# A change to a kernel

A Trainium2 kernel in raw Bass. Each change is traced through the code before it is run; then its result is given, and at the end why.

## The inputs

From the reference program:

~~~python
kernel_name = 'mk_adaln_d2_jaxref_r8_c1f089'
~~~

The reference program's inputs, by name, type and shape:

~~~text
L0_attn_x: float32 [4, 1024, 128]
L0_attn_Wq: float32 [128, 128]
L0_attn_Wk: float32 [128, 128]
L0_attn_Wv: float32 [128, 128]
L0_attn_Wo: float32 [128, 128]
L0_attn_bo: float32 [128]
L0_attn_rel_emb: float32 [32, 16]
L0_ffn_Wg: float32 [8, 128]
L0_ffn_W1: float32 [8, 256, 128]
L0_ffn_b1: float32 [8, 256]
L0_ffn_A1: float32 [8, 16, 128]
L0_ffn_B1: float32 [8, 256, 16]
L0_ffn_W2: float32 [8, 128, 256]
L0_ffn_b2: float32 [8, 128]
L0_ffn_A2: float32 [8, 16, 256]
L0_ffn_B2: float32 [8, 128, 16]
L0_ffn_W3: float32 [8, 256, 128]
L0_ffn_b3: float32 [8, 256]
L0_ffn_A3: float32 [8, 16, 128]
L0_ffn_B3: float32 [8, 256, 16]
L0_c: float32 [4, 128]
L0_wmod: float32 [128, 768]
L1_attn_Wq: float32 [128, 1024]
L1_attn_Wk: float32 [128, 1024]
L1_attn_Wv: float32 [128, 1024]
L1_attn_Wr: float32 [1024, 128]
L1_ffn_wqkv: float32 [2, 128, 1536]
L1_ffn_q_scale: float32 [2, 64]
L1_ffn_k_scale: float32 [2, 64]
L1_ffn_wo: float32 [2, 512, 128]
L1_ffn_ln_g: float32 [2, 128]
L1_ffn_ln_b: float32 [2, 128]
L1_ffn_w1: float32 [2, 128, 682]
L1_ffn_b1: float32 [2, 682]
L1_ffn_w2: float32 [2, 341, 128]
L1_ffn_b2: float32 [2, 128]
L1_c: float32 [4, 128]
L1_wmod: float32 [128, 768]
~~~

## The kernel

This version passes the check below. Parts that the changes do not touch are left out, as marked.

~~~python
import math
from contextlib import ExitStack
import numpy as np
import concourse.bass as bass
from concourse import mybir
F32 = mybir.dt.float32
F32R = mybir.dt.float32r
BF16 = mybir.dt.bfloat16
U32 = mybir.dt.uint32
ALU = mybir.AluOpType
ACT = mybir.ActivationFunctionType
AX = mybir.AxisListType.X
ds = bass.ds
P = 128
BATCH, SEQ, DIM = 4, 1024, 128
TOKENS = BATCH * SEQ
TILES = TOKENS // P
TB = SEQ // P
BANK = 512
HEADS = 16
PAIRS = BATCH * HEADS // 2
HI_BITS = 0xFFFFF000
BIG = 1e30
BUCKETS, MAX_DISTANCE = 32, 128
# ... lines 25 to 30 stand in the diff
    n = 255 - np.arange(384)
    exact = BUCKETS // 2
    pos = np.maximum(n, 1).astype(np.float32)
    large = exact + (np.log(pos / exact) / np.float32(math.log(MAX_DISTANCE / exact)) * (BUCKETS - exact)).astype(np.int32)
    bucket = np.where(n < exact, np.maximum(n, 0), np.minimum(large, BUCKETS - 1))
    sel = np.zeros((BUCKETS + 1, 384), np.float32)
    sel[bucket, np.arange(384)] = -1.0
    sel[BUCKETS - 1] += 1.0
    sel[:, n < 0] = 0.0
    sel[BUCKETS, n < 0] = BIG
    return sel
def rotary_tables():
    half = np.arange(0, LDH, 2, dtype=np.float32)
    inv = (1.0 / 10000.0 ** (half / LDH)).astype(np.float32)
# ... lines 45 to 47 left out
    base = ((half + 0.4 * LDH) / (1.4 * LDH)).astype(np.float32)
    power = ((t - SEQ // 2) / float(LWIN // 2)).astype(np.float32)
    s = (base[None, :] ** power[:, None]).astype(np.float32)
    s = np.concatenate([s, s], -1)
    sign = np.where(np.arange(LDH) < LDH // 2, -1.0, 1.0).astype(np.float32)
    c, n = np.cos(f), np.sin(f) * sign
    return np.stack([c * s, n * s, c / s, n / s]).astype(np.float32)
def band_mask():
    d = np.arange(P)[:, None] + P - np.arange(2 * P)[None, :]
    return np.where((d >= 0) & (d <= LWIN), 0.0, BIG).astype(np.float32)
class Chip:
    pass
def allocate(nc, ctx, g):
    def sb(name, shape, dt=F32):
        return ctx.enter_context(nc.sbuf_tensor(name, shape, dt))
    g.x = sb("x", [P, TILES, DIM])
    g.hT = sb("hT", [P, TOKENS])
    g.ident = sb("ident", [P, P])
    g.mod_cols = sb("mod_cols", [P, 2, 6, BATCH])
    g.gate_rows = sb("gate_rows", [P, 2, 2, BATCH, DIM])
    g.ps = ctx.enter_context(nc.psum_tensor("ps", [P, 8, BANK], F32))
# ... lines 69 to 74 left out
def setup(nc, g):
    stage_sems = []
    with ExitStack() as ctx:
        ctx.callback(give_back, nc, stage_sems)
        def sb(name, shape, dt=F32):
            return ctx.enter_context(nc.sbuf_tensor(name, shape, dt))
        def sem(name):
            return kept(nc, stage_sems, name)
        cT = sb("cT", [P, 2, BATCH])
        silu_c = sb("silu_c", [P, 2, BATCH])
# ... lines 85 to 97 left out
        loaded, bias_loaded, rel_one, silu_done, wide, mod_mm, mod_out, bias_out, stored, step = map(sem, (
            "set_loaded", "set_bias_loaded", "set_rel_one", "set_silu", "set_wide", "set_mod_mm",
            "set_mod_out", "set_bias_out", "set_stored", "set_step"))
        with nc.Block() as block:
            @block.sync
            def _(sp):
                sp.dma_start(cT[:], g.cT).then_inc(loaded, 16)
# ... lines 105 to 129 left out
            def _(pe):
# ... lines 131 to 134 left out
                for l in range(2):
                    for j in range(6):
                        col = (l * 6 + j) * BATCH
# ... lines 138 to 182 left out
def norm_modulate(nc, g, layer, which, add_ga_bo=False, shift=False):
    tag = f"n{layer}{which}_"
    stage_sems = []
    with ExitStack() as ctx:
        ctx.callback(give_back, nc, stage_sems)
        def sem(name):
            return kept(nc, stage_sems, tag + name)
# ... lines 190 to 196 left out
        held = sem("held")
        s_cols, c_cols = g.mod_cols[:, layer, 3 * which, :], g.mod_cols[:, layer, 3 * which + 1, :]
        with nc.Block() as block:
# ... lines 200 to 225 left out
            def _(act):
                with act.Fori(0, BATCH) as b:
# ... lines 228 to 230 left out
                    for half in range(2):
                        for rows in (TOP, LOW) if shift else (slice(0, P),):
                            dst = shifted(g.zA, rows, b, half * BANK, BANK) if shift else \
                                g.hT[:, ds(b * SEQ + half * BANK, BANK)]
                            last = act.activation(dst, g.ps[rows, half, :], ACT.Identity, bias=s_cols[rows, ds(b, 1)],
                                                  scale=c_cols[rows, ds(b, 1)])
# ... lines 237 to 247 left out
def split_project(nc, g):
    stage_sems = []
    with ExitStack() as ctx:
        ctx.callback(give_back, nc, stage_sems)
        def sb(name, shape, dt=F32):
            return ctx.enter_context(nc.sbuf_tensor(name, shape, dt))
        def sem(name):
            return kept(nc, stage_sems, name)
# ... lines 256 to 319 left out
        self.rows = 32 if layer == 0 else 64
# ... lines 321 to 346 left out
    def product(self, J, s):
        if s and s - 1 < self.steps(J - 1):
            return J - 1, s - 1
        if s == 0 and self.steps(J - 2) == 8:
            return J - 2, 7
        return None, None
# ... lines 353 to 372 left out
def settle(eng, sem):
    eng.sem_inc(sem, 1)
def turns(eng, plan, turn):
    last = plan.JOBS // 4 - 1
# ... lines 377 to 385 left out
def attention(nc, g, layer):
    plan = Plan(layer)
    tag = f"a{layer}_"
    rows = plan.rows
# ... lines 390 to 393 left out
    with ExitStack() as ctx:
        ctx.callback(give_back, nc, stage_sems)
        def sb(name, shape, dt=F32):
            return ctx.enter_context(nc.sbuf_tensor(tag + name, shape, dt))
        def sem(name):
            return kept(nc, stage_sems, tag + name)
# ... lines 400 to 413 left out
        probs = [sb(f"probs{n}", [P, 2, 4, SEQ]) for n in range(2)]
        turned = [[sb(f"turned{h}{n}", [P, BANK]) for n in range(2)] for h in range(2)]
        plain_min = sb("plain_min", [P, 16])
        row_min = sb("row_min", [P, 16])
        row_sum = sb("row_sum", [P, 2, 8])
        inv_sum = sb("inv_sum", [P, 8])
        inv_wide = sb("inv_wide", [P, 4, 2, 64])
        inv_rows = sb("inv_rows", [P, BANK])
        out_T = sb("out_T", [P, BANK])
# ... lines 423 to 426 left out
        scores_done = sem("scores_done")
        plain_done = sem("plain_done")
        min_done = sem("min_done")
        probs_done = sem("probs_done")
        turn_done = [sem(f"turn_done{h}") for h in range(2)]
        turned_out = [sem(f"turned_out{h}") for h in range(2)]
        product_done = sem("product_done")
        inv_done = sem("inv_done")
        wide_done = sem("wide_done")
        out_done = sem("out_done")
# ... lines 437 to 441 left out
            v_done = sem("v_done")
# ... lines 443 to 448 left out
            v_done = sem("v_done")
        cleared = sem("cleared")
        held = {e: sem("held_" + e) for e in ("dve", "pool", "sp")}
        def unit(u):
            return u // 2, u % 2
        with nc.Block() as block:
# ... lines 455 to 724 left out
            def _(act):
# ... lines 726 to 735 left out
                def turn(it, jj, J):
                    for s in range(8):
                        i, h = unit(s)
                        if 0 <= J - 1 < JOBS and s < plan.steps(J - 1):
                            wait(act, turn_done[1], it, jj, lambda J2: plan.step(J2 - 1) + s + 1)
                            wait(act, product_done, it, jj, lambda J2: plan.step(J2 - 1) + s - 1)
                            off = plan.first(J - 1, s)
                            act.activation(turned[1][s % 2][:, off:], turn_bank[1][:, off:], ACT.Copy)\
                               .then_inc(turned_out[1], 1)
                        if J < JOBS:
                            wait(act, min_done, it, jj, lambda J2: 8 * J2 + s + 1)
                            if s == 0:
                                wait(act, turn_done[1], it, jj, lambda J2: plan.step(J2 - 1))
                                wait(act, inv_done, it, jj, lambda J2: J2 - 1)
                            slot = 8 * (J % 2) + s
                            width = plan.width(J, i)
                            act.activation(probs[J % 2][:, h, i, 0:width], scores_bank(s)[:, 0:width], ACT.Exp,
                                           bias=row_min[:, slot:slot + 1], scale=-1.0,
                                           accum_out=row_sum[:, J % 2, s:s + 1]).then_inc(probs_done, 1)
                        for key in plan.items(J, s):
                            if key[0] == "prep" and key[2] >= 8:
                                wait(act, item_done, it, jj, lambda J2: plan.index["prep", J2 // 2 + 1, key[2]] + 1)
                                copy_v(it, jj, J, key)
                            if key[0] == "r":
                                wait(act, item_done, it, jj, lambda J2: plan.index["r", J2 - 1, 0] + 1)
                                wait(act, out_done, it, jj, lambda J2: J2 - 1)
                                act.activation(inv_rows[:], shared, ACT.Copy).then_inc(item_out, 1)
# ... lines 763 to 766 left out
def experts(nc, g):
# ... lines 768 to 770 left out
    with ExitStack() as ctx:
        ctx.callback(give_back, nc, stage_sems)
        def sb(name, shape, dt=F32):
            return ctx.enter_context(nc.sbuf_tensor("e_" + name, shape, dt))
        def sem(name):
            return kept(nc, stage_sems, "e_" + name)
# ... lines 777 to 784 left out
        b2 = sb("b2", [EXPERTS, DIM])
# ... lines 786 to 803 left out
        loaded, low_done, merged = sem("loaded"), sem("low_done"), sem("merged")
        logit_mm, logit_out, turn_done, route, exp_done, gate_turned, gate_out = map(sem, (
            "logit_mm", "logit_out", "turn_done", "route", "exp_done", "gate_turned", "gate_out"))
        merges = [("13", a, e) for a in range(2) for e in range(0, EXPERTS, 2)] + [("2", 0, e) for e in range(0, EXPERTS, 2)]
        with nc.Block() as block:
# ... lines 809 to 815 left out
            def _(pe):
# ... lines 817 to 827 left out
                for n, (kind, a, e) in enumerate(merges):
                    if n >= 4:
                        pe.wait_ge(merged, n - 3)
                    for j in range(2):
# ... lines 832 to 834 left out
                        else:
                            for m in range(2):
                                col = (2 * j + m) * DIM
# ... lines 838 to 860 left out
            def _(dve):
# ... lines 862 to 879 left out
                wide = [P, TILES, EXPERTS]
# ... lines 881 to 898 left out
        with nc.Block() as block:
# ... lines 900 to 936 left out
            def _(act):
                act.sem_inc(bias_out, 1)
                with act.Fori(0, CHUNKS) as c:
                    for i in range(EM):
                        act.wait_ge(up_done, c * EM + i + 1)
                        act.activation(silu[i % 2][:], g.ps[:, i % 2, :], ACT.Silu, bias=b13[:, 0, i // 2, i % 2:i % 2 + 1])\
                           .then_inc(silu_done, 1)
                        if i == 1:
                            act.wait_ge(bias_mm, c + 2)
                            act.wait_ge(gated_done, c + 1)
                            act.activation(acc[:].rearrange("p t d -> p (t d)"), g.ps[:, 6, :], ACT.Copy).then_inc(bias_out, 1)
            @block.vector
            def _(dve):
                dve.sem_inc(hidden_done, 2)
                dve.sem_inc(acc_done, 2)
                dve.sem_inc(gated_done, 1)
                def accumulate(c, e):
# ... lines 954 to 958 left out
                    for t in range(4):
                        last = dve.scalar_tensor_tensor(
                            acc[:, t, :], g.ps[:, 4 + e % 2, t * DIM:(t + 1) * DIM],
                            gates[:, ds(c * 4 + t, 1), e:e + 1].rearrange("p a e -> p (a e)"), acc[:, t, :], ALU.mult, ALU.add)
                    last.then_inc(acc_done, 1)
                with dve.Fori(0, CHUNKS) as c:
                    for e in range(EXPERTS):
                        for m in range(2):
# ... lines 967 to 969 left out
                            dve.scalar_tensor_tensor(hidden[e % 2][m][:], g.ps[:, 2 + i % 2, :], b13[:, 1, e, m:m + 1],
                                                     silu[i % 2][:], ALU.add, ALU.mult).then_inc(hidden_done, 1)
# ... lines 972 to 975 left out
                    dve.tensor_tensor(gated[:], acc[:], g.gate_rows[:, 0, 1, ds(c // 2, 1), :].to_broadcast([P, 4, DIM]),
                                      ALU.mult).then_inc(gated_done, 1)
                    dve.wait_ge(gated_done, c + 2)
                    rowsx = g.x[:, ds(c * 4, 4), :]
                    dve.tensor_tensor(rowsx, rowsx, gated[:], ALU.add).then_inc(x_done, 1)
def shifted(z, rows, b, t0, n):
    lo = t0 + (1 if rows.start else 0)
    return z[rows, ds(b, 1), ds(lo, n)].rearrange("p a t -> p (a t)")
TOP, LOW = slice(0, 64), slice(64, 128)
def local_attention(nc, g, layer):
    stage_sems = []
    with ExitStack() as ctx:
        ctx.callback(give_back, nc, stage_sems)
        def sb(name, shape, dt=F32):
            return ctx.enter_context(nc.sbuf_tensor(f"t{layer}_{name}", shape, dt))
# ... lines 991 to 1001 stand in the diff
        norm = sb("norm", [P, 16])
        inv_norm = sb("inv_norm", [P, 16])
# ... lines 1004 to 1033 stand in the diff
                for dst, src in ((w[:], g.wqkv[layer]), (wo[:], g.wo[layer]), (rot[:], g.rotary), (mask[:], g.band)):
                    sp.dma_start(dst, src).then_inc(loaded, 16)
                for n, src in enumerate((g.q_scale, g.k_scale)):
# ... lines 1037 to 1208 stand in the diff
                        d, o = slice(32 * h, 32 * h + 32), slice(32 - 32 * h, 64 - 32 * h)
                        last = dve.tensor_tensor(rot[:, :, a, 1, d], rot[:, :, a, 1, d], sc[:, o].unsqueeze(1).to_broadcast([P, TB, 32]), ALU.mult)
                    last = dve.tensor_tensor(rot[:, :, a, 0, :], rot[:, :, a, 0, :], sc.unsqueeze(1).to_broadcast([P, TB, LDH]), ALU.mult)
                last.then_inc(tables, 1)
# ... lines 1213 to 1288 stand in the diff
        ctx.callback(give_back, nc, stage_sems)
        def sb(name, shape, dt=F32):
            return ctx.enter_context(nc.sbuf_tensor(f"m{layer}_{name}", shape, dt))
        def sem(name):
            return kept(nc, stage_sems, f"m{layer}_{name}")
        CHUNKS = TOKENS // BANK
        SIZES = (P, P, LHID - 2 * P)
        w1 = sb("w1", [P, 2 * LHID])
        w1_scaled = sb("w1_scaled", [P, 2 * LHID])
        w2 = sb("w2", [P, 3, DIM])
        b1 = sb("b1", [P, 2, 3])
        cols = sb("cols", [P, 3])
        mean_of = sb("mean_of", [P, P])
        centred = sb("centred", [P, BANK])
        squares = sb("squares", [P, BANK])
# ... lines 1304 to 1309 left out
        loaded, ready, shift_mm, folded = sem("loaded"), sem("ready"), sem("shift_mm"), sem("folded")
        mean_done, centred_done, square_done, var_done, eps_done, std_done, rstd_done, normed_done = map(sem, (
            "mean_done", "centred_done", "square_done", "var_done", "eps_done", "std_done", "rstd_done", "normed_done"))
        up_done, gelu_done, hidden_done, down_done, z_done, held = map(sem, (
            "up_done", "gelu_done", "hidden_done", "down_done", "z_done", "held"))
        def unit_cols(k, j):
            start = k * LHID + j * P
            return slice(start, start + SIZES[j])
        def z_shifted(z, c):
            return z[:, ds(c // 2, 1), ds((c % 2) * BANK, BANK)].rearrange("p a t -> p (a t)")
        with nc.Block() as block:
            @block.sync
            def _(sp):
                for dst, src in ((w1[:], g.mw1[layer]), (w2[:], g.mw2[layer]), (b1[:], g.mb1[layer]), (cols[:], g.mcols[layer])):
                    sp.dma_start(dst, src).then_inc(loaded, 16)
            @block.gpsimd
            def _(pool):
                pool.memset(mean_of[:], 1.0 / DIM).then_inc(ready, 1)
            @block.tensor
            def _(pe):
                def mean(n, c):
                    pe.wait_ge(centred_done, n + 1)
                    pe.matmul(g.ps[:, 0, :], mean_of[:], z_shifted(g.zB, c), start=True, stop=True).then_inc(mean_done, 1)
                def var(n):
                    pe.wait_ge(square_done, n + 1)
                    pe.wait_ge(eps_done, n + 1)
                    pe.matmul(g.ps[:, 1, :], mean_of[:], squares[:], start=True, stop=True).then_inc(var_done, 1)
# ... lines 1337 to 1344 left out
                def down(c, u, j):
                    pe.wait_ge(hidden_done, c * 3 + j + 3)
                    if j == 0:
                        pe.wait_ge(z_done, c + 1)
                    pe.matmul(g.ps[:, 6 + u, :], w2[0:SIZES[j], j, :], hidden[j][0:SIZES[j], :], start=(j == 0),
                              stop=(j == 2)).then_inc(down_done, 1)
                pe.sem_inc(down_done, 3)
                pe.wait_ge(loaded, 64)
                pe.wait_ge(ready, 1)
# ... lines 1354 to 1373 left out
            def _(act):
                def square(n):
                    act.wait_ge(centred_done, n + 2)
                    if not isinstance(n, int):
                        act.wait_ge(var_done, n)
                    act.activation(squares[:], centred[:], ACT.Square).then_inc(square_done, 1)
# ... lines 1380 to 1382 left out
                def gate(c, u, j):
                    i = 3 * u + j
                    act.wait_ge(up_done, c * 3 + j + 1)
                    rows = slice(0, SIZES[j])
# ... lines 1387 to 1399 left out
            def _(dve):
# ... lines 1401 to 1416 left out
                def norm(n, u):
# ... lines 1418 to 1423 left out
                def multiply(c, u, j):
                    i = 3 * u + j
                    rows = slice(0, SIZES[j])
# ... lines 1427 to 1430 left out
                def add(c, u):
                    dve.wait_ge(down_done, c * 3 + 6)
                    for rows in (TOP, LOW):
                        t0 = (c % 2) * BANK
                        last = dve.scalar_tensor_tensor(shifted(g.zA, rows, c // 2, t0, BANK), g.ps[rows, 6 + u, :], cols[rows, 2:3],
                                                        shifted(g.zB, rows, c // 2, t0, BANK), ALU.add, ALU.add)
                    last.then_inc(z_done, 1)
# ... lines 1438 to 1458 left out
        def sem(name):
            return kept(nc, stage_sems, "f_" + name)
# ... lines 1461 to 1492 left out
def program(nc, g, stages=("l0a", "l0f", "l1a", "l1f")):
    with ExitStack() as ctx:
# ... lines 1495 to 1514 left out
        if "l1f" in stages:
            g.zA = ctx.enter_context(nc.sbuf_tensor("zA", [P, BATCH, SEQ + 1], F32))
            g.zB = ctx.enter_context(nc.sbuf_tensor("zB", [P, BATCH, SEQ + 1], F32))
# ... lines 1518 to 1525 left out
def store(nc, g):
    stored = nc.alloc_semaphore("stored")
# ... lines 1528 to 1597 left out
~~~

## The check

Each version is built for the chip and then run in the instruction-level simulator with its race detector on. The run must end, and the outputs must be finite and agree with the reference within bounds. A version can fail by a data race, a semaphore race, a deadlock, NaN or inf, wrong values, a read of memory that it has not written, or a refusal by the build. The simulator fills memory that was never written with NaN and refuses most reads of bytes that still belong to an earlier tile.

## Change 1, to the kernel above

~~~diff
--- before.py
+++ after.py
@@ -25,6 +25,7 @@
 EXPERTS, HIDDEN, RANK = 8, 256, 16
 LDEPTH, LHEADS, LDH, LWIN = 2, 8, 64, 64
 INNER = LHEADS * LDH
+WINDOW = 64
 LHID = int(DIM * 4 * 2 / 3)
 EPS = 1e-5
 def bias_selector():
@@ -991,11 +992,12 @@
         def sem(name):
             return kept(nc, stage_sems, f"t{layer}_{name}")
         G = 4
+        KEYS = P + WINDOW
         w = sb("w", [P, 3 * INNER])
         wo = sb("wo", [P, 4, DIM])
         scale_rows = sb("scale_rows", [P, 2, LDH])
         rot = sb("rot", [P, TB, 2, 2, LDH])
-        mask = sb("mask", [P, 2, 192])
+        mask = sb("mask", [P, 2, KEYS])
         half = sb("half", [P, 16])
         h_tile = [sb(f"h_tile{n}", [P, P]) for n in range(2)]
         squares = sb("squares", [P, 2 * INNER])
@@ -1004,30 +1006,53 @@
         by_cos = sb("by_cos", [P, 16, LDH])
         by_sin = sb("by_sin", [P, 16, LDH])
         rotated = sb("rotated", [P, 16, LDH])
-        q_T = [sb(f"q_T{n}", [P, 4, P]) for n in range(2)]
-        k_T = [sb(f"k_T{n}", [P, 4, P]) for n in range(4)]
-        v = [sb(f"v{n}", [P, INNER]) for n in range(4)]
+        q_T = [[sb(f"q_T{n}{odd}", [P, 4, P]) for odd in range(2)] for n in range(2)]
+        k_ring = sb("k_ring", [P, 4, (TB + 1) * P])
+        v_ring = sb("v_ring", [P, TB + 1, INNER])
         row_min = sb("row_min", [P, 2, G])
-        row_sum = sb("row_sum", [P, 2, 2 * G])
-        inv_sum = sb("inv_sum", [P, 2 * G])
+        row_sum = sb("row_sum", [P, 2, G])
+        inv_sum = sb("inv_sum", [P, 2, G])
         probs = [sb(f"probs{n}", [P, G, 2 * P]) for n in range(2)]
         probs_T = [sb(f"probs_T{n}", [P, 2, BANK]) for n in range(2)]
-        out = sb("out", [P, INNER])
         out_T = sb("out_T", [P, 4, P])
-        loaded, ready, tables = sem("loaded"), sem("ready"), sem("tables")
-        h_done, qkv_done, square_done, v_done, sum_done, rotate_done = map(sem, (
-            "h_done", "qkv_done", "square_done", "v_done", "sum_done", "rotate_done"))
-        root_done, inv_done, pool_step, rotated_done = map(sem, ("root_done", "inv_done", "pool_step", "rotated_done"))
-        scores_done, min_done, probs_done = map(sem, ("scores_done", "min_done", "probs_done"))
-        turn_done, out5, out6 = map(sem, ("turn_done", "out5", "out6"))
-        product_done, norm_out, proj_done, sum_inv, inv_sum_done, held = map(sem, (
-            "product_done", "norm_out", "proj_done", "sum_inv", "inv_sum_done", "held"))
+        h_done = sem("h_done")
+        qkv_done = sem("qkv_done")
+        square_done, v_done = sem("square_done"), sem("v_done")
+        sum_done = sem("sum_done")
+        root_done = sem("root_done")
+        floor_done, inv_done = sem("floor_done"), sem("inv_done")
+        rotate_done = sem("rotate_done")
+        pool_step = sem("pool_step")
+        rotated_done = sem("rotated_done")
+        front_done = sem("front_done")
+        q_out, k_out = sem("q_out"), sem("k_out")
+        proj_done = sem("proj_done")
+        z_done = sem("z_done")
+        scores_done = sem("scores_done")
+        min_done = sem("min_done")
+        probs_done = sem("probs_done")
+        inv_sum_done = sem("inv_sum_done")
+        scaled_done = sem("scaled_done")
+        turn_done = sem("turn_done")
+        turned5, turned6 = sem("turned5"), sem("turned6")
+        product_done = sem("product_done")
+        out_done = sem("out_done")
+        loaded, ready, tables, held = sem("loaded"), sem("ready"), sem("tables"), sem("held")
+        held_dve = sem("held_dve")
         qk_banks = g.ps[:, 0:2, :].rearrange("p a n -> p (a n)")
         heads_of = lambda ap: ap.rearrange("p (h d) -> p h d", d=LDH)
-        G0, BACK, G1, FRONT = range(4)
-        USES = 4 * TB
-        def use(t, k):
-            return 4 * t - 1 + k if t else (0, None, 1, 2)[k]
+        flat = lambda ap: ap.rearrange("p j t -> p (j t)")
+        def reach(eng, sem, count):
+            if not isinstance(count, int) or count > 0:
+                eng.wait_ge(sem, count)
+        def batches(eng, turn):
+            for t in range(TB):
+                turn(0, t)
+            with eng.Fori(1, BATCH) as b:
+                for t in range(TB):
+                    turn(b, t)
+        def exists(b, t, n):
+            return not isinstance(b, int) or t - n >= 0
         with nc.Block() as block:
             @block.sync
             def _(sp):
@@ -1037,172 +1062,266 @@
                     sp.dma_start(scale_rows[:, n, :], src[layer].partition_broadcast(P)).then_inc(loaded, 16)
             @block.gpsimd
             def _(pool):
-                pool.memset(half[:], 0.5)
-                for t in probs + [k_T[3], v[3]]:
-                    last = pool.memset(t[:], 0.0)
-                last.then_inc(ready, 1)
                 def take(b, t):
                     pool.tensor_copy(h_tile[t % 2][:], g.zA[:, ds(b, 1), ds(t * P, P)].rearrange("p a t -> p (a t)"))\
                         .then_inc(h_done, 1)
-                def front(n, nxt, turns_before):
-                    pool.wait_ge(sum_done, n + 1)
+                def front(n):
+                    reach(pool, sum_done, n + 1)
                     settle(pool, held)
                     pool.tensor_tensor(norm[:], norm[:], half[:], ALU.pow).then_inc(root_done, 1)
-                    if nxt is not None:
-                        pool.wait_ge(qkv_done, n + 1)
-                        take(*nxt)
-                    pool.wait_ge(rotate_done, n + 2)
+                    reach(pool, rotate_done, n + 1)
                     settle(pool, held)
-                    if turns_before is not None:
-                        pool.wait_ge(turn_done, turns_before)
-                        settle(pool, held)
+                    reach(pool, front_done, n)
+                    settle(pool, held)
                     pool.tensor_tensor(rotated[:], by_cos[:], by_sin[:], ALU.add).then_inc(pool_step, 1)
-                    pool.wait_ge(pool_step, n + 1)
-                    pool.wait_ge(inv_done, n + 1)
+                    reach(pool, pool_step, n + 1)
+                    settle(pool, held)
+                    reach(pool, inv_done, n + 1)
                     settle(pool, held)
                     pool.tensor_tensor(rotated[:], rotated[:], inv_norm[:].unsqueeze(2).to_broadcast([P, 16, LDH]),
                                        ALU.mult).then_inc(rotated_done, 1)
+                def scale(k, s):
+                    reach(pool, inv_sum_done, k + 1)
+                    settle(pool, held)
+                    pool.tensor_tensor(probs[s][:, :, P - WINDOW:], probs[s][:, :, P - WINDOW:],
+                                       inv_sum[:, s, :].unsqueeze(2).to_broadcast([P, G, KEYS]), ALU.mult)\
+                        .then_inc(scaled_done, 1)
                 take(0, 0)
                 take(0, 1)
-                front(0, (0, 2), None)
-                with pool.Fori(0, BATCH) as b:
-                    for t in range(TB):
-                        b2 = b if t + 3 < TB else (b + 1) % BATCH
-                        front(b * TB + t + 1, (b2, (t + 3) % TB), b * USES + use(t, G0) + 1)
+                pool.memset(half[:], 0.5)
+                for t in probs + [k_ring] + q_T[0] + q_T[1]:
+                    pool.memset(t[:], 0.0)
+                pool.memset(v_ring[:, 0, :], 0.0).then_inc(ready, 1)
+                pool.wait_ge(ready, 1)
+                front(0)
+                pool.wait_ge(qkv_done, 1)
+                take(0, 2)
+                def turn(b, t):
+                    T = b * TB + t
+                    front(T + 1)
+                    scale(2 * T, 0)
+                    reach(pool, qkv_done, T + 2)
+                    ahead = t + 3
+                    take(b if ahead < TB else (b + 1) % BATCH, ahead % TB)
+                    scale(2 * T + 1, 1)
+                batches(pool, turn)
             @block.tensor
             def _(pe):
-                pe.wait_ge(loaded, 96)
-                pe.wait_ge(ready, 1)
-                pe.sem_inc(product_done, 2)
                 def qkv(n, t):
-                    pe.wait_ge(h_done, n + 1)
-                    pe.wait_ge(rotate_done, n + 1)
-                    pe.wait_ge(v_done, n + 1)
-                    pe.wait_ge(square_done, n + 1)
+                    reach(pe, h_done, n + 1)
+                    reach(pe, rotate_done, n)
+                    reach(pe, square_done, n)
                     for a in range(3):
+                        if a == 2:
+                            reach(pe, v_done, n)
+                            reach(pe, z_done, n - 3)
                         mm = pe.matmul(g.ps[:, a, :], h_tile[t % 2][:], w[:, a * INNER:(a + 1) * INNER], start=True, stop=True)
                     mm.then_inc(qkv_done, 1)
-                def scores(b, t, s):
-                    pe.wait_ge(probs_done, b * 2 * TB + 2 * t + s + 1)
-                    pe.wait_ge(out5, b * USES + use(t, G0) + 1)
-                    pe.wait_ge(out6, b * USES + use(t, G0) + 1)
+                def scores(k, t, s):
+                    reach(pe, probs_done, k)
                     for j in range(G):
                         h = s * G + j
-                        r = slice(64 * (h % 2), 64 * (h % 2) + 64)
-                        for prev in range(2):
-                            keys = k_T[(t - 1 + prev) % 4]
-                            col = j // 2 * 2 * P + prev * P
-                            mm = pe.matmul(g.ps[:, 3 + j % 2, col:col + P], q_T[t % 2][r, h // 2, :],
-                                           keys[r, h // 2, :], start=True, stop=True)
+                        mm = pe.matmul(g.ps[:, 3 + j // 2, j % 2 * KEYS:(j % 2 + 1) * KEYS], q_T[t % 2][h % 2][:, h // 2, :],
+                                       k_ring[:, h // 2, t * P + P - WINDOW:(t + 2) * P], start=True, stop=True)
                     mm.then_inc(scores_done, 1)
-                def banks_free(b, t, k):
-                    n = b * USES + use(t, k) + 1
-                    pe.wait_ge(out5, n)
-                    pe.wait_ge(out6, n)
-                def turn(b, t, s):
-                    banks_free(b, t, G0 if s == 0 else G1)
-                    pe.wait_ge(probs_done, b * 2 * TB + 2 * t + s + 2)
+                def turn_probs(k, s):
+                    reach(pe, scaled_done, k + 1)
+                    if s == 0:
+                        reach(pe, turned5, k)
+                        reach(pe, turned6, k)
                     for j in range(G):
-                        for prev in range(2):
-                            col = j * 2 * P + prev * P
-                            mm = pe.transpose(g.ps[:, 5 + col // BANK, col % BANK:col % BANK + P],
-                                              probs[s][:, j, prev * P:(prev + 1) * P], g.ident[:])
+                        for own in range(2):
+                            col = j % 2 * 2 * P + own * P
+                            mm = pe.transpose(g.ps[:, 5 + j // 2, col:col + P], probs[s][:, j, own * P:(own + 1) * P], g.ident[:])
                     mm.then_inc(turn_done, 1)
-                def product(b, t, s):
-                    n = b * USES + use(t, (G0, G1)[s]) + 2
-                    pe.wait_ge(out5, n)
-                    pe.wait_ge(out6, n)
-                    pe.wait_ge(v_done, b * TB + t + 2)
-                    if s == 0:
-                        pe.wait_ge(norm_out, b * TB + t + 1)
-                    for j in range(G):
-                        h = s * G + j
-                        for prev in range(2):
-                            col = j * 2 * P + prev * P
-                            mm = pe.matmul(g.ps[:, 7, h * LDH:(h + 1) * LDH],
-                                           probs_T[s][:, col // BANK, col % BANK:col % BANK + P],
-                                           v[(t - 1 + prev) % 4][:, h * LDH:(h + 1) * LDH], start=(prev == 0), stop=(prev == 1))
+                def product(k, t, s):
+                    reach(pe, turned5, k + 1)
+                    reach(pe, turned6, k + 1)
+                    reach(pe, out_done, k - 1)
+                    for pair in range(2):
+                        for own in range(2):
+                            for odd in range(2):
+                                h = s * G + 2 * pair + odd
+                                col = odd * 2 * P + own * P
+                                mm = pe.matmul(g.ps[64 * odd:64 * odd + 64, 7, h // 2 * P:(h // 2 + 1) * P],
+                                               v_ring[:, t + own, h * LDH:(h + 1) * LDH], probs_T[s][:, pair, col:col + P],
+                                               start=(own == 0), stop=(own == 1), tile_position=(0, 64 * odd))
                     mm.then_inc(product_done, 1)
-                def back(b, t, at_use):
-                    pe.wait_ge(out5, b * USES + at_use + 1)
-                    pe.wait_ge(out6, b * USES + at_use + 1)
-                    pe.wait_ge(norm_out, b * TB + t + 2)
+                def project(n):
+                    reach(pe, out_done, 2 * n + 2)
+                    reach(pe, v_done, n + 4)
                     for j in range(4):
-                        mm = pe.transpose(g.ps[:, 5, j * P:(j + 1) * P], out[:, j * P:(j + 1) * P], g.ident[:])
-                    mm.then_inc(turn_done, 1)
-                    pe.wait_ge(out5, b * USES + at_use + 2)
-                    for j in range(4):
-                        mm = pe.matmul(g.ps[:, 6, 0:P], wo[:, j, :], out_T[:, j, :], start=(j == 0), stop=(j == 3))
+                        mm = pe.matmul(g.ps[:, 2, 0:P], wo[:, j, :], out_T[:, j, :], start=(j == 0), stop=(j == 3))
                     mm.then_inc(proj_done, 1)
-                def front_turn(n, free):
-                    pe.wait_ge(rotated_done, n + 1)
-                    if free is not None:
-                        banks_free(*free)
+                def front_turn(n):
+                    reach(pe, rotated_done, n + 1)
+                    reach(pe, turned5, 2 * n - 1)
+                    reach(pe, turned6, 2 * n - 1)
                     for a in range(2):
                         for j in range(4):
                             mm = pe.transpose(g.ps[:, 5 + a, j * P:(j + 1) * P],
                                               rotated[:, 8 * a + 2 * j:8 * a + 2 * j + 2, :].rearrange("p h d -> p (h d)"),
                                               g.ident[:])
-                    mm.then_inc(turn_done, 1)
+                    mm.then_inc(front_done, 1)
+                def turn(b, t):
+                    T = b * TB + t
+                    scores_at(b, t, 0)
+                    if exists(b, t, 2):
+                        project(T - 2)
+                    if exists(b, t, 1):
+                        turn_probs(2 * T - 1, 1)
+                        product(2 * T - 2, (t - 1) % TB, 0)
+                    qkv(T + 2, t + 2)
+                    scores_at(b, t, 1)
+                    turn_probs(2 * T, 0)
+                    front_turn(T + 1)
+                    if exists(b, t, 1):
+                        product(2 * T - 1, (t - 1) % TB, 1)
+                def scores_at(b, t, s):
+                    T = b * TB + t
+                    if s == 0:
+                        reach(pe, q_out, T + 1)
+                        reach(pe, k_out, T + 1)
+                    scores(2 * T + s, t, s)
+                pe.wait_ge(loaded, 96)
+                pe.wait_ge(ready, 1)
                 qkv(0, 0)
-                front_turn(0, None)
-                with pe.Fori(0, BATCH) as b:
-                    for t in range(TB):
-                        n = b * TB + t + 1
-                        scores(b, t, 0)
-                        qkv(n, t + 1)
-                        turn(b, t, 0)
-                        scores(b, t, 1)
-                        product(b, t, 0)
-                        if t:
-                            back(b, t - 1, use(t, BACK))
-                        turn(b, t, 1)
-                        front_turn(n, (b, t, FRONT))
-                        product(b, t, 1)
-                    back(b, TB - 1, USES - 1)
+                front_turn(0)
+                qkv(1, 1)
+                batches(pe, turn)
+                last = BATCH * TB - 1
+                project(last - 1)
+                pe.wait_ge(q_out, last + 2)
+                pe.wait_ge(k_out, last + 2)
+                turn_probs(2 * last + 1, 1)
+                product(2 * last, TB - 1, 0)
+                product(2 * last + 1, TB - 1, 1)
+                pe.wait_ge(z_done, last)
+                project(last)
             @block.scalar
             def _(act):
-                act.sem_inc(square_done, 1)
-                act.sem_inc(v_done, 1)
-                act.sem_inc(probs_done, 1)
-                def front(n, t):
-                    act.wait_ge(qkv_done, n + 1)
-                    if not isinstance(n, int):
-                        act.wait_ge(sum_done, n)
+                def square(n):
+                    reach(act, qkv_done, n + 1)
+                    reach(act, sum_done, n)
                     act.activation(squares[:], qk_banks, ACT.Square).then_inc(square_done, 1)
-                    if not isinstance(n, int):
-                        act.wait_ge(product_done, n * 2 - 2)
-                    act.activation(v[t % 4][:], g.ps[:, 2, :], ACT.Copy).then_inc(v_done, 1)
-                def exps(b, t, s):
-                    i = b * 2 * TB + 2 * t + s
-                    act.wait_ge(min_done, i + 1)
-                    act.wait_ge(turn_done, b * USES + use(t, G0) + 1)
+                def take_v(n, t):
+                    reach(act, qkv_done, n + 1)
+                    act.activation(v_ring[:, t % TB + 1, :], g.ps[:, 2, :], ACT.Copy).then_inc(v_done, 1)
+                def exps(k, s):
+                    reach(act, min_done, k + 1)
+                    reach(act, turn_done, k - 1)
+                    reach(act, inv_sum_done, k - 1)
                     for j in range(G):
-                        mm = act.activation(probs[s][:, j, 64:], g.ps[:, 3 + j % 2, j // 2 * 256 + 64:j // 2 * 256 + 256], ACT.Exp,
-                                            bias=row_min[:, s, j:j + 1], scale=-1.0,
-                                            accum_out=row_sum[:, t % 2, s * G + j:s * G + j + 1])
-                    mm.then_inc(probs_done, 1)
-                def evacuate(b, at_use, dst):
-                    act.wait_ge(turn_done, b * USES + at_use + 2)
-                    act.activation(dst, g.ps[:, 6, :], ACT.Copy).then_inc(out6, 1)
-                def group_out(b, t, s):
-                    act.wait_ge(product_done, b * 2 * TB + 2 * t + s + 1)
-                    evacuate(b, use(t, (G0, G1)[s]), probs_T[s][:, 1, :])
-                flat = lambda t4: t4[:].rearrange("p j t -> p (j t)")
-                front(0, 0)
-                act.wait_ge(turn_done, 1)
-                act.activation(flat(k_T[0]), g.ps[:, 6, :], ACT.Copy).then_inc(out6, 1)
-                with act.Fori(0, BATCH) as b:
-                    for t in range(TB):
-                        exps(b, t, 0)
-                        front(b * TB + t + 1, t + 1)
-                        group_out(b, t, 0)
-                        exps(b, t, 1)
-                        group_out(b, t, 1)
-                        evacuate(b, use(t, FRONT), flat(k_T[(t + 1) % 4]))
+                        done = act.activation(probs[s][:, j, P - WINDOW:], g.ps[:, 3 + j // 2, j % 2 * KEYS:(j % 2 + 1) * KEYS],
+                                              ACT.Exp, bias=row_min[:, s, j:j + 1], scale=-1.0,
+                                              accum_out=row_sum[:, s, j:j + 1])
+                    done.then_inc(probs_done, 1)
+                def evacuate(k, s):
+                    reach(act, turn_done, k + 1)
+                    reach(act, product_done, k - 1)
+                    act.activation(probs_T[s][:, 1, :], g.ps[:, 6, :], ACT.Copy).then_inc(turned6, 1)
+                def take_out(k, s):
+                    reach(act, product_done, k + 1)
+                    act.activation(flat(out_T[:, 2 * s:2 * s + 2, :]), g.ps[:, 7, 2 * s * P:2 * (s + 1) * P], ACT.Copy)\
+                       .then_inc(out_done, 1)
+                def take_k(n, t):
+                    reach(act, front_done, n + 1)
+                    t = t % TB + 1
+                    act.activation(k_ring[:, :, t * P:(t + 1) * P], g.ps[:, 6, :].rearrange("p (j t) -> p j t", j=4), ACT.Copy)\
+                       .then_inc(k_out, 1)
+                def turn(b, t):
+                    T = b * TB + t
+                    exps(2 * T, 0)
+                    if exists(b, t, 1):
+                        evacuate(2 * T - 1, 1)
+                        take_out(2 * T - 2, 0)
+                    square(T + 2)
+                    exps(2 * T + 1, 1)
+                    take_v(T + 2, t + 2)
+                    evacuate(2 * T, 0)
+                    take_k(T + 1, t + 1)
+                    if exists(b, t, 1):
+                        take_out(2 * T - 1, 1)
+                act.wait_ge(ready, 1)
+                square(0)
+                take_v(0, 0)
+                take_k(0, 0)
+                square(1)
+                take_v(1, 1)
+                batches(act, turn)
+                last = BATCH * TB - 1
+                evacuate(2 * last + 1, 1)
+                take_out(2 * last, 0)
+                take_out(2 * last + 1, 1)
             @block.vector
             def _(dve):
+                def rotate(n, t, a):
+                    if a == 0:
+                        reach(dve, qkv_done, n + 1)
+                        reach(dve, pool_step, n)
+                    wide = [P, 8, LDH]
+                    qk = heads_of(g.ps[:, a, :])
+                    dve.tensor_tensor(by_cos[:, 8 * a:8 * a + 8, :], qk, rot[:, t % TB, a, 0, :].unsqueeze(1).to_broadcast(wide), ALU.mult)
+                    for h in range(2):
+                        d, o = slice(32 * h, 32 * h + 32), slice(32 - 32 * h, 64 - 32 * h)
+                        last = dve.tensor_tensor(by_sin[:, 8 * a:8 * a + 8, d], qk[:, :, o],
+                                                 rot[:, t % TB, a, 1, d].unsqueeze(1).to_broadcast([P, 8, 32]), ALU.mult)
+                    if a == 1:
+                        last.then_inc(rotate_done, 1)
+                def sum_squares(n):
+                    reach(dve, square_done, n + 1)
+                    dve.tensor_reduce(norm[:], heads_of(squares[:]), AX, ALU.add).then_inc(sum_done, 1)
+                def invert_norm(n):
+                    reach(dve, root_done, n + 1)
+                    reach(dve, rotated_done, n)
+                    dve.tensor_scalar(inv_norm[:], norm[:], 1e-12, None, ALU.max).then_inc(floor_done, 1)
+                    reach(dve, floor_done, n + 1)
+                    dve.reciprocal(inv_norm[:], inv_norm[:]).then_inc(inv_done, 1)
+                def mins(k, t, s):
+                    reach(dve, scores_done, k + 1)
+                    settle(dve, held_dve)
+                    for j in range(G):
+                        sc = g.ps[:, 3 + j // 2, j % 2 * KEYS:(j % 2 + 1) * KEYS]
+                        last = dve.tensor_tensor_reduce(out=sc, in0=sc, in1=mask[:, min(t, 1), :], scale=1.0, scalar=3e38,
+                                                        op0=ALU.add, op1=ALU.min, accum_out=row_min[:, s, j:j + 1])
+                    last.then_inc(min_done, 1)
+                def invert_sum(k, s):
+                    reach(dve, probs_done, k + 1)
+                    reach(dve, scaled_done, k - 1)
+                    dve.reciprocal(inv_sum[:, s, :], row_sum[:, s, :]).then_inc(inv_sum_done, 1)
+                def evacuate(k, s):
+                    reach(dve, turn_done, k + 1)
+                    reach(dve, product_done, k - 1)
+                    dve.tensor_copy(probs_T[s][:, 0, :], g.ps[:, 5, :]).then_inc(turned5, 1)
+                def take_q(n, t):
+                    reach(dve, front_done, n + 1)
+                    for odd, rows in enumerate((TOP, LOW)):
+                        last = dve.tensor_copy(flat(q_T[t % 2][odd][rows]), g.ps[rows, 5, :])
+                    last.then_inc(q_out, 1)
+                def add(n, b, t):
+                    reach(dve, proj_done, n + 1)
+                    for rows in (TOP, LOW):
+                        last = dve.tensor_tensor(shifted(g.zB, rows, b, t * P, P), shifted(g.zA, rows, b, t * P, P),
+                                                 g.ps[rows, 2, 0:P], ALU.add)
+                    last.then_inc(z_done, 1)
+                def turn(b, t):
+                    T = b * TB + t
+                    mins(2 * T, t, 0)
+                    invert_norm(T + 1)
+                    if exists(b, t, 2):
+                        add(T - 2, b if t >= 2 else b - 1, (t - 2) % TB)
+                    if exists(b, t, 1):
+                        evacuate(2 * T - 1, 1)
+                    invert_sum(2 * T, 0)
+                    rotate(T + 2, t + 2, 0)
+                    mins(2 * T + 1, t, 1)
+                    rotate(T + 2, t + 2, 1)
+                    evacuate(2 * T, 0)
+                    take_q(T + 1, t + 1)
+                    invert_sum(2 * T + 1, 1)
+                    sum_squares(T + 2)
                 dve.wait_ge(loaded, 96)
+                dve.wait_ge(ready, 1)
                 for a in range(2):
                     sc = scale_rows[:, a, :]
                     for h in range(2):
@@ -1213,76 +1332,19 @@
                 dve.wait_ge(tables, 1)
                 dve.tensor_scalar(rot[:, :, 0], rot[:, :, 0], -8.0, None, ALU.mult).then_inc(tables, 1)
                 dve.wait_ge(tables, 2)
-                dve.sem_inc(rotate_done, 1)
-                dve.sem_inc(norm_out, 1)
-                def front_sum(n, t):
-                    dve.wait_ge(square_done, n + 2)
-                    dve.tensor_reduce(norm[:], heads_of(squares[:]), AX, ALU.add).then_inc(sum_done, 1)
-                    if not isinstance(n, int):
-                        dve.wait_ge(pool_step, n)
-                    wide = [P, 8, LDH]
-                    for a in range(2):
-                        qk = heads_of(g.ps[:, a, :])
-                        dve.tensor_tensor(by_cos[:, 8 * a:8 * a + 8, :], qk, rot[:, t % TB, a, 0, :].unsqueeze(1).to_broadcast(wide), ALU.mult)
-                        for h in range(2):
-                            d, o = slice(32 * h, 32 * h + 32), slice(32 - 32 * h, 64 - 32 * h)
-                            last = dve.tensor_tensor(by_sin[:, 8 * a:8 * a + 8, d], qk[:, :, o],
-                                                     rot[:, t % TB, a, 1, d].unsqueeze(1).to_broadcast([P, 8, 32]), ALU.mult)
-                    last.then_inc(rotate_done, 1)
-                def front_inv(n):
-                    dve.wait_ge(root_done, n + 1)
-                    if not isinstance(n, int):
-                        dve.wait_ge(rotated_done, n)
-                    dve.tensor_scalar(inv_norm[:], norm[:], 1e-12, None, ALU.max).then_inc(sum_inv, 1)
-                    dve.wait_ge(sum_inv, n + 1)
-                    dve.reciprocal(inv_norm[:], inv_norm[:]).then_inc(inv_done, 1)
-                def mins(b, t, s):
-                    dve.wait_ge(scores_done, b * 2 * TB + 2 * t + s + 1)
-                    settle(dve, held)
-                    for j in range(G):
-                        sc = g.ps[:, 3 + j % 2, j // 2 * 256 + 64:j // 2 * 256 + 256]
-                        last = dve.tensor_tensor_reduce(out=sc, in0=sc, in1=mask[:, min(t, 1), :], scale=1.0, scalar=3e38,
-                                                        op0=ALU.add, op1=ALU.min, accum_out=row_min[:, s, j:j + 1])
-                    last.then_inc(min_done, 1)
-                def evacuate(b, at_use, dst):
-                    dve.wait_ge(turn_done, b * USES + at_use + 2)
-                    dve.tensor_copy(dst, g.ps[:, 5, :]).then_inc(out5, 1)
-                def group_out(b, t, s):
-                    dve.wait_ge(product_done, b * 2 * TB + 2 * t + s + 1)
-                    evacuate(b, use(t, (G0, G1)[s]), probs_T[s][:, 0, :])
-                def normalise(b, t):
-                    dve.wait_ge(probs_done, b * 2 * TB + 2 * t + 3)
-                    dve.reciprocal(inv_sum[:], row_sum[:, t % 2, :]).then_inc(inv_sum_done, 1)
-                    dve.wait_ge(product_done, b * 2 * TB + 2 * t + 4)
-                    dve.wait_ge(inv_sum_done, b * TB + t + 1)
-                    dve.tensor_tensor(heads_of(out[:]), heads_of(g.ps[:, 7, :]), inv_sum[:].unsqueeze(2).to_broadcast([P, 8, LDH]),
-                                      ALU.mult).then_inc(norm_out, 1)
-                def back(b, t, at_use):
-                    evacuate(b, at_use, out_T[:].rearrange("p j t -> p (j t)"))
-                    dve.wait_ge(proj_done, b * TB + t + 1)
-                    for rows in (TOP, LOW):
-                        last = dve.tensor_tensor(shifted(g.zB, rows, b, t * P, P), shifted(g.zA, rows, b, t * P, P),
-                                                 g.ps[rows, 6, 0:P], ALU.add)
-                    last.then_inc(out6, 1)
-                flat = lambda t4: t4[:].rearrange("p j t -> p (j t)")
-                front_sum(0, 0)
-                front_inv(0)
-                dve.wait_ge(turn_done, 1)
-                dve.tensor_copy(flat(q_T[0]), g.ps[:, 5, :]).then_inc(out5, 1)
-                with dve.Fori(0, BATCH) as b:
-                    for t in range(TB):
-                        n = b * TB + t + 1
-                        mins(b, t, 0)
-                        front_sum(n, t + 1)
-                        group_out(b, t, 0)
-                        mins(b, t, 1)
-                        if t:
-                            back(b, t - 1, use(t, BACK))
-                        front_inv(n)
-                        group_out(b, t, 1)
-                        evacuate(b, use(t, FRONT), flat(q_T[(t + 1) % 2]))
-                        normalise(b, t)
-                    back(b, TB - 1, USES - 1)
+                rotate(0, 0, 0)
+                rotate(0, 0, 1)
+                sum_squares(0)
+                invert_norm(0)
+                take_q(0, 0)
+                rotate(1, 1, 0)
+                rotate(1, 1, 1)
+                sum_squares(1)
+                batches(dve, turn)
+                last = BATCH * TB - 1
+                add(last - 1, BATCH - 1, TB - 2)
+                evacuate(2 * last + 1, 1)
+                add(last, BATCH - 1, TB - 1)
 def mlp(nc, g, layer):
     stage_sems = []
     with ExitStack() as ctx:
~~~

### Trace

1. The diff, hunk by hunk.
 - Constants: `WINDOW = 64`, and `KEYS = P + WINDOW` = 192.
 - Buffers: `q_T` becomes four zero-padded tiles. `k_T` and `v` become `k_ring` [P,4,1152] and `v_ring` [P,9,512]. `out` goes, and `row_sum` and `inv_sum` become [P,2,4].
 - Semaphores: `front_done`, `q_out`, `k_out`, `z_done`, `scaled_done`, `turned5`, `turned6`, `out_done`, `floor_done` and `held_dve` come in. The `use` arithmetic and the initial `sem_inc` lines go.
 - Loops: `batches` unrolls batch 0, then runs `Fori(1, BATCH)`. There are 32 turns, T = 0..31.
 - Pool: memsets, `front`, and the new `scale` of the probabilities.
 - PE: banks 0-2 qkv, 3-4 scores, 5-6 transposes, 7 product by column tile, 2 project.
 - ACT: squares, v, exps, bank 6 and bank 7 evacuation, k.
 - DVE: rotate, mins, bank 5 evacuation, q, add, and an epilogue.

2. Space. The two rings take 36,864 bytes, `q_T`, `probs` and `probs_T` 8,192 each, `rot` 8,192, `w` 6,144, and the other local tiles about 30 KB. The printed long-lived tiles (`x`, `hT`, `gate_rows`, `zA`, `zB`) add about 74 KB. This is well under the 208 KiB usable, and no limit is near.

3. Is a ring slot written before it is read? `take_k(0, 0)` writes slot 1, columns 128..255. `scores` at t=0 reads columns 64..255: 64 zeros from the memset and slot 1, after `k_out` >= 1. At t=7 it reads 960..1151, inside the 1152. `v_ring[:, 0]` is the zeroed tile and `take_v(n,t)` writes slot t%8+1. The product of tile T-1 in turn T has no direct v wait, but turn T-1 ran `qkv(T+1)`, which waited `v_done` >= T+1. That covers tile T-1.

4. Does the ring overwrite live keys at a batch edge? In turn 7 `take_k(8, 8)` writes slot 1, last read by scores of t=1. `front_done` 9 is raised by later PE work, and matmuls complete in program order. Slot 1 of `v_ring` is rewritten in turn 6, slot 2 in turn 7, after tiles 0 and 1 were consumed. No live slot is hit.

5. First trips for deadlock. The prologue gives `h_done` 2 before the memsets, `qkv(0)`, square, v, rotate, sum, root, inverse, `front_turn(0)`, then q and k. `take(0, 2)` follows `qkv_done` 1. In turn 0, `scores(0)` waits counts of 1 on `q_out` and `k_out`. `qkv(2)` needs `h_done` 3, `rotate_done` 2, `square_done` 2 and `v_done` 2, all supplied by the prologues. `scores(1)` needs `probs_done` 1. `turn_probs(0)` needs `scaled_done` 1, from `scale(0, 0)`. `front_turn(1)` needs `turned5` and `turned6` >= 1. Each is supplied by an earlier line on the other queues.

6. A middle trip, T=10. `project(8)` needs `out_done` 18 (pairs 0..17, the last at the end of turn 9) and `v_done` 12 (`take_v(11)`, turn 9). `turn_probs(19)` needs `scaled_done` 20, from `scale(19, 1)` in turn 9. `product(18)` needs `turned5` and `turned6` 19. `qkv(12)` needs `z_done` 9, that is `add(8)`, done by DVE this turn after `proj_done` 9. `front_turn(11)` needs both turned counts 21, from `evacuate(20, 0)`. `product(19)` needs counts of 20 and `out_done` 18. The loop advances.

7. Bank 7 in the steady state: can `product(2T-1)` write while ACT reads bank 7 for `take_out(2T-2, 0)`? `front_turn(T+1)` stands before that product and waits `turned6` >= 2T+1, which ACT raises in `evacuate(2T, 0)` after `take_out(2T-2, 0)`. ACT is strict FIFO, and the wait covers a later completion. The next `product(2T)` follows `project(T-1)`, which waits `out_done` >= 2T. Ordered.

8. Bank 7 in the epilogue lacks that `front_turn`. `product(63, ..., 1)` waits `turned6` 64 and `out_done` >= 62. ACT raises 64 in `evacuate(63, 1)`, before `take_out(62, 0)`. So PE can write columns 256..511 while ACT reads columns 0..255 of the same bank and quadrants. The bytes are disjoint. The Trainium skill's PSUM page says such an overlap collides on the chip. Whether the detector counts disjoint columns is not shown, so this stays a possible bank conflict.

9. Banks 0 and 1: `square` and `rotate` both wait only `qkv_done`, so ACT and DVE may read one bank together. The removed `front_sum` waited `square_done` first. The same page lists read against read as colliding, yet neither changes bytes; this is a second possible report.

10. The column-tiled product: outputs [64,128] start at partition 0 or 64 and match `tile_position=(0, 64 * odd)`. `start` clears only the two quadrants written, and the `own` pair closes before the next pair opens in those quadrants. Earlier finished columns keep their data. This is sound.

11. Bank 2 is shared by v, project and add. `project(n)` holds `reach(pe, v_done, n + 4)`, so that `take_v(n+3)` has read the bank. In turn T that is n = T-2 and a count of T+2. The question is what the same wait asks outside the loop.

12. Count `v_done`. The only increment is in `take_v`. The calls are `take_v(0, 0)`, `take_v(1, 1)`, and one `take_v(T + 2, t + 2)` per turn. 8 turns in batch 0 and 24 in the Fori make 32. The total is 34. The old `act.sem_inc(v_done, 1)` is removed, and the ACT epilogue only evacuates and takes out.

13. Epilogue, `last = BATCH * TB - 1` = 31. `project(last - 1)` is n=30: `out_done` 62 and `v_done` 34, met exactly. Then `turn_probs(63, 1)`, both products and `pe.wait_ge(z_done, last)`: 30 adds in turns 2..31 and `add(30)` give 31, met. `project(last)` is n=31: `out_done` 64 is met, but `v_done` must reach 35. It stops at 34. The count is an int above 0, so `reach` emits the wait.

14. Consequence: PE waits for ever, the last `proj_done` is never raised, and DVE stands in `add(31)` at `proj_done` >= 32. No queue has another `take_v`. The block cannot end, on any schedule.

15. Ranking. The missing thirty-fifth `v_done` is certain on every schedule. The overlaps of steps 8 and 9 come earlier in time, but they touch disjoint or only read bytes and count only if bank sharing itself is reported. The forecast is a hang at the last projection, with a bank conflict as the main alternative.

Verdict before the run: it deadlocks (chance of passing: 3 in 100).

### Result

The version failed with a data race.

~~~text
PsumBankConflict: PSUM bank conflict (core 0): Activation READ(ps) and the earlier DVE READ(ps) both use PSUM bank 0, partitions 0-31, and nothing orders them: the earlier instruction is DVE instruction #5769 and engine Activation is only synchronized with DVE instructions through #5759.
Prior Instruction I-12963 : DVE TensorTensor out=[dt.float32@t0_by_sin_set+32:[[1024, 128], [64, 8], [1, 32]]] in=[dt.float32@ps_set:[[4096, 128], [64, 8], [1, 32]], dt.float32@t0_rot_set+96:[[2048, 128], [0, 8], [1, 32]]] op=AluOpType.mult 
Current Instruction I-12338 : ACT Activation wait:S[t0_qkv_done]>=1 out=[dt.float32@t0_squares_set:[[1024, 128], [1, 1024]]] in=[dt.float32@ps_set:[[4096, 128], [1, 1024]], 0, 1, 0] func=ActivationFunctionType.Square  update:S[t0_square_done]++1
~~~

## Trying a fix

Step 9 found it: bank 0 is read by `square(0)` (ACT, `qkv_done` >= 1) and by DVE #5769, the `by_sin` half of `rotate(0, 0, 0)`. Restore the `square_done` order in `rotate`. Steps 8 and 13 hold too; their waits on `out_done` and `v_done` are mended.

~~~diff
--- before.py
+++ after.py
@@ -1138,5 +1138,5 @@
                     reach(pe, turned5, k + 1)
                     reach(pe, turned6, k + 1)
-                    reach(pe, out_done, k - 1)
+                    reach(pe, out_done, k)
                     for pair in range(2):
                         for own in range(2):
@@ -1150,5 +1150,4 @@
                 def project(n):
                     reach(pe, out_done, 2 * n + 2)
-                    reach(pe, v_done, n + 4)
                     for j in range(4):
                         mm = pe.matmul(g.ps[:, 2, 0:P], wo[:, j, :], out_T[:, j, :], start=(j == 0), stop=(j == 3))
@@ -1168,4 +1167,5 @@
                     scores_at(b, t, 0)
                     if exists(b, t, 2):
+                        reach(pe, v_done, T + 2)
                         project(T - 2)
                     if exists(b, t, 1):
@@ -1191,4 +1191,5 @@
                 batches(pe, turn)
                 last = BATCH * TB - 1
+                pe.wait_ge(v_done, last + 3)
                 project(last - 1)
                 pe.wait_ge(q_out, last + 2)
@@ -1259,4 +1260,5 @@
                     if a == 0:
                         reach(dve, qkv_done, n + 1)
+                        reach(dve, square_done, n + 1)
                         reach(dve, pool_step, n)
                     wide = [P, 8, LDH]
~~~

`rotate(T + 2)` now follows `square(T + 2)`, whose own waits need only earlier DVE work, so no cycle forms. `product(63)` waits `out_done` 63, raised by `take_out(62, 0)`. The last `v_done` wait is 34, exactly the total, and both final projections stand behind it; the loop keeps T + 2. The remaining risk is another unordered pair or a wrong value that the first stop hid. A pass is likely. Chance of passing: 83 in 100.

The patched version passed the check.

The run confirms that the patched version ends without a reported conflict and with values in bounds, in the simulator only, not on a chip. It cures the fault by a real order, giving up the overlap of `rotate` with the two-bank `square`. The `out_done` and `v_done` hunks were not tested alone. The forecast's "need only earlier DVE work" is false as written: `square` also waits `reach(act, qkv_done, n + 1)`, which PE raises.

## Why change 1 failed

The deciding rule is in the Trainium skill's PSUM page: two engines in one bank and quadrant collide, reads against reads included. The removed `front_sum` was protected by `dve.wait_ge(square_done, n + 2)`, where one count came from `act.sem_inc(square_done, 1)`. That page measures `PSUM_COLLISION` and mostly wrong data in colliding reads, so a chip would be harmed when the two overlap, which a shared start condition makes likely (not run).

The trace in hindsight. Step 9 found the pair and the removed wait, but played it down: "yet neither changes bytes; this is a second possible report". Step 15 then ranked the hang first, leaving open whether two reads count. The PSUM page includes ScalarE reads against VectorE reads, and the result counts the bank conflict as a data race. With no order in the code, this fault stands at the first tile, while the hang needs the last projection. Step 9's "both wait only `qkv_done`" is also inexact: `square` waits `sum_done` and `rotate` waits `pool_step` as well. Both of those counts belong to earlier tiles, so they do not order the pair.

The hang of steps 12 to 14 recounts correctly: 34 increments against a wait for 35 (not run). The patched version lacks it, since the loop keeps `T + 2` and the epilogue asks for `last + 3`, which is 34.

Step 8 is also right about the order: `out_done` 62 does not cover `take_out(62, 0)`. The patched version waits `out_done` k, here 63. Its doubt concerns only the detector, and no run shows that pair; for the chip the same page measured collisions at disjoint columns. Step 2 overstates one sum: the other local tiles come to 23,840 bytes, not about 30 KB, and its conclusion stands.

To carry over. When a change moves an engine's read of a PSUM bank onto the producer's semaphore alone, check that it is still ordered against every other engine's access to that bank and quadrant, reads included. An unordered pair at the first tile ranks ahead of a hang in the epilogue.
